# A change to a kernel

A Trainium2 kernel in raw Bass for eight cores. Each change is traced through the code before it is run; then its result is given, and at the end why.

## The inputs

From the reference program:

~~~python
kernel_name = 'mk_sandwich_d1_jaxref_1024_9a4362'
~~~

The reference program's inputs, by name, type and shape, before any split over the cores:

~~~text
L0_attn_x: float32 [8, 4096, 1024]
L0_attn_W_qkv: float32 [1024, 3072]
L0_attn_W_o: float32 [1024, 1024]
L0_ffn_w1: float32 [4096, 1024]
L0_ffn_b1: float32 [4096]
L0_ffn_w2: float32 [1024, 4096]
L0_ffn_b2: float32 [1024]
L0_ffn_gamma: float32 [1024]
L0_ffn_beta: float32 [1024]
~~~

## The kernel

This version passes the check below. Parts that the changes do not touch are left out, as marked.

~~~python
import numpy as np
import contextlib
import concourse.bass as bass
import concourse.mybir as mybir
from concourse.bass_utils import run_bass_kernel_spmd
F32 = mybir.dt.float32
BF16 = mybir.dt.bfloat16
FP8 = mybir.dt.float8e4
I32 = mybir.dt.int32
AF = mybir.ActivationFunctionType
ALU = mybir.AluOpType
AX = mybir.AxisListType
M32 = 12582912.0
EPS = 1e-5
D = 1024
HID = 4096
NWP = 32
def build(NT=4096):
    T = NT // 128
    assert T == 32
    nc = bass.Bass("TRN2", target_bir_lowering=False)
    x_h = nc.dram_tensor("x", [NT, D], F32, kind="ExternalInput").ap()
    wqkv_h = nc.dram_tensor("w_qkv", [D, 3 * D], F32, kind="ExternalInput").ap()
    wo_h = nc.dram_tensor("w_o", [D, D], F32, kind="ExternalInput").ap()
    w1_h = nc.dram_tensor("w1", [HID, D], F32, kind="ExternalInput").ap()
    b1_h = nc.dram_tensor("b1", [1, HID], F32, kind="ExternalInput").ap()
    w2_h = nc.dram_tensor("w2", [D, HID], F32, kind="ExternalInput").ap()
    b2_h = nc.dram_tensor("b2", [1, D], F32, kind="ExternalInput").ap()
    gamma_h = nc.dram_tensor("gamma", [1, D], F32, kind="ExternalInput").ap()
    beta_h = nc.dram_tensor("beta", [1, D], F32, kind="ExternalInput").ap()
    out_h = nc.dram_tensor("out", [NT, D], F32, kind="ExternalOutput").ap()
    x1_h = nc.dram_tensor("x1s", [NT, D], F32, kind="Internal").ap()
    es = contextlib.ExitStack()
    SB_BYTES = 212768
    arena = es.enter_context(nc.sbuf_tensor("arena", [128, SB_BYTES // 4], F32))
    base = (nc.sbuf_base - SB_BYTES + 31) // 32 * 32
    def at(name, off, shape, dt):
        return nc.alloc_sbuf_tensor_at(name, [128] + shape, dt, offset=base + off).ap()
    O_WQKV = 0
    O_WO = O_WQKV + 49152
    O_W1 = O_WO + 16384
    O_W2 = O_W1 + 32768
    O_X = O_W2 + 32768
    O_H1T = O_X + 16384
    O_H1F = O_H1T + 4096
    O_KT = O_H1F + 4096
    O_KF = O_KT + 4096
    O_QF = O_KF + 4096
    O_QT = O_QF + 4096
    O_V = O_QT + 2048
    O_Y = O_V + 2048
    O_SBD = O_Y + 2048
    O_SC = O_SBD + 2048
    O_KSQ = O_SC + 4096
    O_JUNK = O_KSQ + 4096
    O_PC = O_JUNK + 1024
    O_LT = O_PC + 16384
    O_WQT = O_LT + 4096
    O_MASK = O_WQT + 2048
    O_ONES = O_MASK + 256
    O_B1R = O_ONES + 512
    O_ST = O_B1R + 2048
    assert O_ST + 2048 <= SB_BYTES
    wqkv = at("wqkv", O_WQKV, [8, 3072], BF16)
    wo = at("wo", O_WO, [8, 1024], BF16)
    w1p = at("w1p", O_W1, [4, HID], BF16)
    w1q = w1p.bitcast(FP8).rearrange("p b (n e) -> p b n e", e=2)
    w2p = at("w2p", O_W2, [16, D], BF16)
    w2q = w2p.bitcast(FP8).rearrange("p b (n e) -> p b n e", e=2)
    kst = at("kst", O_W1, [8, 1024], F32)
    wost = at("wost", O_W2, [8, 1024], F32)
    xs = at("xs", O_X, [4, 1024], F32)
    h1t = at("h1t", O_H1T, [2, 1024], BF16)
    h1f = at("h1f", O_H1F, [2, 8, 128], BF16)
    kt = at("kt", O_KT, [2, 1024], BF16)
    kf = at("kf", O_KF, [2, 8, 128], BF16)
    qf = at("qf", O_QF, [2, 8, 128], BF16)
    qt = at("qt", O_QT, [1024], BF16)
    vt = at("vt", O_V, [1024], BF16)
    yf = at("yf", O_Y, [8, 128], BF16)
    sbd = at("sbd", O_SBD, [8, 128], BF16)
    scT = at("scT", O_SC, [2, 8, 128], BF16)
    ksq = at("ksq", O_KSQ, [1024], F32)
    junk = at("junk", O_JUNK, [512], BF16)
    pc = at("pc", O_PC, [4, 1024], F32)
    lt = at("lt", O_LT, [2, 1024], BF16)
    wqtp = at("wqtp", O_WQT, [2, 512], BF16)
    wqt = wqtp.bitcast(FP8).rearrange("p i (n e) -> p i n e", e=2)
    mask = at("mask", O_MASK, [128], BF16)
    ones = at("ones", O_ONES, [128], F32)
    b1r = at("b1r", O_B1R, [1024], BF16)
    st = at("st", O_ST, [512], F32)
    iid = at("iid", O_KSQ, [128], I32)
# ... lines 94 to 100 left out
    zb = at("zb", O_WQKV + 40960, [2, 1024], F32)
    gam = at("gam", O_PC, [1024], F32)
    bet = at("bet", O_PC + 4096, [1024], F32)
    b2b = at("b2b", O_PC + 8192, [1024], F32)
    h4 = at("h4", O_PC + 12288, [1024], F32)
    xq1t = [at("xq1t0", O_LT, [1152], BF16), at("xq1t1", O_KSQ, [1152], BF16)]
    xq1f = [at("xq1f0", O_H1T, [9, 128], BF16), at("xq1f1", O_H1F, [9, 128], BF16)]
    _sc = [0]
    def cols(n):
        a = _sc[0]
        _sc[0] += n
        assert _sc[0] <= 512
        return st[:, a:a + n]
    epsv, eps2v = cols(1), cols(1)
    bn1, mv1, sd1, r1, nb1 = cols(12), cols(4), cols(2), cols(2), cols(2)
# ... lines 116 to 120 left out
    acc1, acc2, tot = cols(NWP), cols(NWP), cols(2)
    wm, wms, th, nth = cols(2), cols(2), cols(2), cols(2)
# ... lines 123 to 125 left out
    def c1(ap, i):
        return ap[:, i:i + 1]
    PP = [es.enter_context(nc.psum_tensor(f"pp{i}", [128, 1024], F32)) for i in range(3)]
    PZ = es.enter_context(nc.psum_tensor("pz", [128, 1024], F32))
    PM = PZ[:, 0:512]
    PSS = PZ[:, 512:1024]
    def nK(t):
        return 0 if t == 0 else 3 + 7 * (t - 1)
    def nQ(t):
        return 1 if t == 0 else 3 + 7 * (t - 1) + 3
    def nV(t):
        return 2 if t == 0 else 3 + 7 * (t - 1) + 5
    def nSC(t, g):
        return 3 + 7 * t + 1 + g
    def nY(t):
        return 3 + 7 * t + 4
    def nWO(t):
        return 3 + 7 * t + 6
    def nF(t, s):
        if t == 0:
            return 3 + 7 * (T - 1) + (0, 3, 5, 7)[s]
        return 3 + 7 * T + 1 + 4 * (t - 1) + s
    def pair(n):
        return PP[n % 3]
    def half(n, h):
        return PP[n % 3][:, h * 512:(h + 1) * 512]
    def sem(name):
        return es.enter_context(nc.semaphore(name))
    s_fr = [sem(f"pair_emptied{i}") for i in range(3)]
    def emptied(n, h=1):
        return 2 * (n // 3) + 1 + h
    def before(n, h=1):
        return 2 * (n // 3) - 1 + h
# ... lines 159 to 163 left out
    s_qld, s_vld = sem("wq_loaded"), sem("wv_loaded")
    s_kc, s_osum, s_oc = sem("wk_centred"), sem("wo_summed"), sem("wo_centred")
# ... lines 166 to 170 left out
    s_sd2, s_bn3, s_sd3 = sem("ln2_sd"), sem("ln3_stats"), sem("ln3_sd")
    s_ksq, s_ksr, s_ksd = sem("k_squares"), sem("k_sums"), sem("k_sd")
    s_h1tp = [sem(f"h1_transposed{i}") for i in range(2)]
    s_ktp = [sem(f"k_transposed{i}") for i in range(2)]
    s_qtp = [sem(f"q_transposed{i}") for i in range(2)]
    s_K, s_Q, s_V = sem("pe_k"), sem("pe_q"), sem("pe_v")
    s_sc, s_Y, s_upd, s_wo = sem("pe_scores"), sem("pe_y"), sem("pe_state"), sem("pe_wo")
    s_S = sem("state_out")
    s_wld = [sem(f"piece_loaded{i}") for i in range(4)]
    s_abs, s_lt, s_q = sem("piece_summed"), sem("piece_lt"), sem("piece_quantized")
    s_wtp = [sem(f"piece_transposed{i}") for i in range(2)]
    s_tot, s_mm, s_th = sem("w_total"), sem("pe_w_mean"), sem("w_threshold")
    s_gbl = [sem(f"affine_loaded{i}") for i in range(3)]
    s_xq1 = sem("xq1")
    s_xq1tp = [sem(f"xq1_transposed{i}") for i in range(2)]
    s_f1, s_f2 = sem("pe_ffn1"), sem("pe_ffn2")
    s_xq2 = sem("xq2")
    s_xq2tp = [sem(f"xq2_transposed{i}") for i in range(4)]
    s_z, s_bn5, s_sd5, s_r5, s_zn, s_out = (sem("z_out"), sem("ln5_stats"), sem("ln5_sd"),
                                            sem("ln5_r"), sem("zn"), sem("out_ready"))
    plan = [[] for _ in range(T)]
    todo = ([("sum", 0, j) for j in range(NWP)], [("sum", 1, j) for j in range(NWP)],
            [("quant", 0, j) for j in range(NWP)] + [("quant", 1, j) for j in range(NWP)])
    for i in range(T):
        if i < 8:
            plan[i] = todo[0][4 * i:4 * i + 4]
        elif i < 16:
            plan[i] = todo[1][4 * (i - 8):4 * (i - 8) + 4] + todo[2][2 * (i - 9):2 * (i - 8)] * (i >= 9)
        else:
            plan[i] = todo[2][14 + 4 * (i - 16):18 + 4 * (i - 16)]
    pieces = [p for row in plan for p in row]
    assert len(pieces) == 4 * NWP
    place = {p: q for q, p in enumerate(pieces)}
    nsum = [sum(1 for p in pieces[:q] if p[0] == "sum") for q in range(len(pieces))]
    nqua = [sum(1 for p in pieces[:q] if p[0] == "quant") for q in range(len(pieces))]
    def piece_src(p):
        j = p[2]
        if p[1] == 0:
            return w1_h[j * 128:(j + 1) * 128, :]
        return (w2_h[(j // 4) * 128:(j // 4 + 1) * 128, :]
                .rearrange("p (e b n) -> p e b n", e=2, b=4)[:, :, j % 4, :])
    es.enter_context(nc.Block())
    def pe_program(PE):
        def proj(u, n, c0, sem_done):
            hf = h1f[:, u % 2]
            for h in range(2):
                if before(n, h) > 0:
                    PE.wait_ge(s_fr[n % 3], before(n, h))
                for kk in range(8):
                    if u == 0 and c0 == 1024 and h == 0:
                        PE.wait_ge(s_kc, kk + 1)
                    mi = PE.matmul(half(n, h), lhsT=hf[:, kk, :],
                                   rhs=wqkv[:, kk, c0 + h * 512:c0 + (h + 1) * 512],
                                   start=(kk == 0), stop=(kk == 7))
                mi.then_inc(sem_done, 1)
        def scores(t, g):
            n = nSC(t, g)
            PE.wait_ge(s_fr[n % 3], before(n))
            for h in range(8 * g, 8 * g + 8):
                par, j = h % 2, h // 2
                a = par * 512 + (j - 4 * g) * 128
                mi = PE.matmul(pair(n)[:, a:a + 128],
                               lhsT=kf[par * 64:par * 64 + 64, t % 2, j, :],
                               rhs=qf[par * 64:par * 64 + 64, t % 2, j, :],
                               start=True, stop=True, tile_position=(par * 64, 0),
                               skip_group_check=True)
            mi.then_inc(s_sc, 1)
        def attend(t):
            n = nY(t)
            PE.wait_ge(s_fr[n % 3], before(n))
            if t == 0:
                PE.wait_ge(s_S0, 1)
            else:
                PE.wait_ge(s_S, 2 * t)
            for j in range(8):
                PE.matmul(pair(n)[:, j * 128:(j + 1) * 128], lhsT=sbd[:, j, :],
                          rhs=qf[:, t % 2, j, :], start=(j % 4 == 0), stop=False,
                          skip_group_check=True)
            PE.wait_ge(s_fr[nV(t) % 3], emptied(nV(t)))
            for g in range(2):
                PE.wait_ge(s_fr[nSC(t, g) % 3], emptied(nSC(t, g)))
                for h in range(8 * g, 8 * g + 8):
                    par, j = h % 2, h // 2
                    mi = PE.matmul(pair(n)[par * 64:par * 64 + 64, j * 128:(j + 1) * 128],
                                   lhsT=vt[:, h * 64:(h + 1) * 64], rhs=scT[:, par, j, :],
                                   start=False, stop=True, tile_position=(0, par * 64),
                                   skip_group_check=True)
                mi.then_inc(s_Y, 1)
        def state(t):
            for h in range(16):
                par, j = h % 2, h // 2
                mi = PE.matmul(PSS[par * 64:par * 64 + 64, j * 64:(j + 1) * 64],
                               lhsT=kt[:, t % 2, h * 64:(h + 1) * 64],
                               rhs=vt[:, h * 64:(h + 1) * 64],
                               start=(t == 0 and h < 2), stop=True,
                               tile_position=(0, par * 64), skip_group_check=True)
            mi.then_inc(s_upd, 1)
        def out_proj(t):
            n = nWO(t)
            PE.wait_ge(s_fr[nY(t) % 3], emptied(nY(t)))
            for h in range(2):
                PE.wait_ge(s_fr[n % 3], before(n, h))
                for kk in range(8):
                    if t == 0 and h == 0:
                        PE.wait_ge(s_oc, kk + 1)
                    mi = PE.matmul(half(n, h), lhsT=yf[:, kk, :],
                                   rhs=wo[:, kk, h * 512:(h + 1) * 512],
                                   start=(kk == 0), stop=(kk == 7))
                mi.then_inc(s_wo, 1)
        def ffn1(t, slabs):
            xf = xq1f[t % 2]
            if 0 in slabs:
                PE.wait_ge(s_xq1tp[t % 2], 16 * (t // 2 + 1))
            for s in slabs:
                n = nF(t, s)
                PE.wait_ge(s_fr[n % 3], before(n))
                for h in range(2):
                    b = 2 * s + h
                    g = b % 4
                    PE.matmul(half(n, h), lhsT=xf[32 * g:32 * g + 4, 8, :],
                              rhs=b1r[32 * g:32 * g + 4, (b // 4) * 512:(b // 4) * 512 + 512],
                              start=True, stop=False, tile_position=(32 * g, 0),
                              skip_group_check=True)
            for s in slabs:
                n = nF(t, s)
                for h in range(2):
                    c0 = (2 * s + h) * 512
                    for kk in range(8):
                        mi = PE.matmul(half(n, h), lhsT=xf[:, kk, :],
                                       rhs=w1q[:, kk % 4, c0:c0 + 512, kk // 4],
                                       start=False, stop=(kk == 7), skip_group_check=True)
                mi.then_inc(s_f1, 1)
        def ffn2(t):
            for h in range(2):
                if t >= 1:
                    PE.wait_ge(s_z, 2 * (t - 1) + h + 1)
                for kk in range(32):
                    if h == 0 and kk % 8 == 0:
                        PE.wait_ge(s_xq2tp[kk // 8], 16 * (t + 1))
                    mi = PE.matmul(PZ[:, h * 512:(h + 1) * 512], lhsT=xq2f[:, t % 2, kk, :],
                                   rhs=w2q[:, kk % 16, h * 512:(h + 1) * 512, kk // 16],
                                   start=(kk == 0), stop=(kk == 31))
                mi.then_inc(s_f2, 1)
        PE.wait_ge(s_cst, 1)
        for i in range(-1, T):
            t, u = i, i + 1
            if u < T:
                PE.wait_ge(s_h1tp[u % 2], 16 * (u // 2 + 1))
                proj(u, nK(u), 1024, s_K)
            else:
                PE.wait_ge(s_wtp[0], 16 * NWP)
                PE.wait_ge(s_wtp[1], 16 * NWP)
                PE.wait_ge(s_b1r, 16 * 16)
                ffn1(0, [0])
            if t >= 0:
                PE.wait_ge(s_ktp[t % 2], 16 * (t // 2 + 1))
                PE.wait_ge(s_qtp[t % 2], 16 * (t // 2 + 1))
                scores(t, 0)
                scores(t, 1)
            if u < T:
                if u == 0:
                    PE.wait_ge(s_qld, 16)
                proj(u, nQ(u), 0, s_Q)
            else:
                ffn1(0, [1])
            if t >= 0:
                attend(t)
                if t < T - 1:
                    state(t)
            if u < T:
                if u == 0:
                    PE.wait_ge(s_vld, 16)
                proj(u, nV(u), 2048, s_V)
            else:
                ffn1(0, [2])
            if i in (8, 16):
                k = i // 8 - 1
                PE.wait_ge(s_tot, k + 1)
                PE.matmul(PM[:, k:k + 1], lhsT=ones[:], rhs=c1(tot, k), start=True,
                          stop=True, skip_group_check=True).then_inc(s_mm, 1)
            if t >= 0:
                out_proj(t)
        ffn1(0, [3])
        for t in range(T):
            if t + 1 < T:
                ffn1(t + 1, [0, 1])
                ffn1(t + 1, [2, 3])
            ffn2(t)
    def dve_program(V):
        def ln1(t):
            xb = xs[:, t % 4]
            V.wait_ge(s_xld[t % 4], 16 * (t // 4 + 1))
            V.bn_stats(out=bn1[:, 0:6], in_=xb[:, 0:512])
            V.bn_stats(out=bn1[:, 6:12], in_=xb[:, 512:1024])
            V.drain()
            V.bn_aggr(out=mv1[:, 2 * (t % 2):2 * (t % 2) + 2], in_=bn1[:]).then_inc(s_bn1, 1)
        def ln1_r(t):
            p = t % 2
            V.wait_ge(s_sd1, t + 1)
            V.reciprocal(out=c1(r1, p), in_=c1(sd1, p))
            V.drain()
            V.tensor_scalar(out=c1(nb1, p), in0=c1(mv1, 2 * p), scalar1=c1(r1, p),
                            scalar2=-1.0, op0=ALU.mult, op1=ALU.mult).then_inc(s_r1, 1)
        def x1(t):
            n = nWO(t)
            xb = xs[:, t % 4]
            V.wait_ge(s_sd2, t + 1)
            V.reciprocal(out=r2, in_=c1(sd2, t % 2))
            V.drain()
            for h in range(2):
                V.scalar_tensor_tensor(out=xb[:, h * 512:(h + 1) * 512], in0=half(n, h),
                                       scalar=r2, in1=xb[:, h * 512:(h + 1) * 512],
                                       op0=ALU.mult, op1=ALU.add).then_inc(s_fr[n % 3], 1)
        def ln3(t):
            xb = xs[:, t % 4]
            V.drain()
            V.bn_stats(out=bn3[:, 0:6], in_=xb[:, 0:512])
            V.bn_stats(out=bn3[:, 6:12], in_=xb[:, 512:1024])
            V.drain()
            V.bn_aggr(out=mv3[:, 2 * t:2 * t + 2], in_=bn3[:]).then_inc(s_bn3, 1)
        def masks(t):
            if t >= 1:
                V.wait_ge(s_Y, 2 * t)
            for g in range(2):
                n = nSC(t, g)
                V.wait_ge(s_sc, 2 * t + g + 1)
                V.tensor_tensor(
                    out=scT[:, :, 4 * g:4 * g + 4, :],
                    in0=pair(n).rearrange("p (a j n) -> p a j n", a=2, j=4),
                    in1=mask[:].unsqueeze(1).unsqueeze(1).broadcast_to([128, 2, 4, 128]),
                    op=ALU.mult).then_inc(s_fr[n % 3], 2)
        def k_sums(t):
            V.wait_ge(s_ksq, t + 1)
            V.tensor_reduce(out=khs, in_=ksq[:].rearrange("p (h e) -> p h e", e=64),
                            axis=AX.X, op=ALU.add).then_inc(s_ksr, 1)
        def v_scaled(t):
            n = nV(t)
            V.wait_ge(s_ksd, t + 1)
            V.reciprocal(out=rk, in_=ksd)
            V.drain()
            V.wait_ge(s_V, 2 * t + 2)
            V.tensor_tensor(out=vt[:].rearrange("p (h e) -> p h e", e=64),
                            in0=pair(n).rearrange("p (h e) -> p h e", e=64),
                            in1=rk.unsqueeze(-1).broadcast_to([128, 16, 64]),
                            op=ALU.mult).then_inc(s_fr[n % 3], 2)
        def quant_piece(p):
            q = place[p]
            j = nqua[q]
            V.wait_ge(s_lt, j + 1)
            if j >= 2:
                V.wait_ge(s_wtp[j % 2], 16 * (j // 2))
            V.scalar_tensor_tensor(out=wqt[:, j % 2].rearrange("p n e -> p e n"),
                                   in0=pc[:, q % 4].rearrange("p (e n) -> p e n", e=2),
                                   scalar=c1(th, p[1]),
                                   in1=lt[:, j % 2].rearrange("p (e n) -> p e n", e=2),
                                   op0=ALU.is_gt, op1=ALU.subtract,
                                   saturate=False).then_inc(s_q, 1)
        def w_total(k):
            V.wait_ge(s_abs, NWP * (k + 1))
            V.tensor_reduce(out=c1(tot, k), in_=(acc1, acc2)[k], axis=AX.X,
                            op=ALU.add).then_inc(s_tot, 1)
        def w_threshold(k):
            V.wait_ge(s_mm, k + 1)
            V.tensor_scalar(out=c1(wm, k), in0=PM[:, k:k + 1], scalar1=1.0 / (D * HID),
                            scalar2=EPS, op0=ALU.mult, op1=ALU.max)
            V.drain()
            V.tensor_scalar(out=c1(wms, k), in0=c1(wm, k), scalar1=1.0 / 127.0,
                            scalar2=None, op0=ALU.mult)
            V.tensor_scalar(out=c1(th, k), in0=c1(wm, k), scalar1=0.5, scalar2=None,
                            op0=ALU.mult)
            V.tensor_scalar(out=c1(nth, k), in0=c1(wm, k), scalar1=-0.5, scalar2=None,
                            op0=ALU.mult)
            V.drain().then_inc(s_th, 1)
        def front_a(t):
            V.wait_ge(s_xld[t % 4], 16 * ((T + t) // 4 + 1))
            if t == 0:
                V.wait_ge(s_gbl[0], 16)
                V.wait_ge(s_gbl[1], 16)
            if t < 2:
                V.memset(xq1t[t][:, 1024:1152], 0.0)
            V.scalar_tensor_tensor(out=h4[:], in0=xs[:, t % 4], scalar=c1(mv3, 2 * t),
                                   in1=gam[:], op0=ALU.subtract, op1=ALU.mult)
            V.drain()
            V.scalar_tensor_tensor(out=h4[:], in0=h4[:], scalar=c1(c3, t), in1=bet[:],
                                   op0=ALU.mult, op1=ALU.add)
# ... lines 456 to 482 left out
        def absmax(t, s):
            n = nF(t, s)
            V.wait_ge(s_fr[n % 3], emptied(n))
            V.tensor_reduce(out=c1(amq, s), in_=gsb[:, s * 1024:(s + 1) * 1024], axis=AX.X,
                            op=ALU.max, apply_absolute_value=True)
# ... lines 488 to 523 left out
        def ln5_r(t):
            p = t % 2
            V.wait_ge(s_sd5, t + 1)
            V.reciprocal(out=c1(r5, p), in_=c1(sd5, p))
            V.drain()
            V.tensor_scalar(out=c1(nb5, p), in0=c1(mv5, 2 * p), scalar1=c1(r5, p),
                            scalar2=-1.0, op0=ALU.mult, op1=ALU.mult).then_inc(s_r5, 1)
        def final(t):
            V.wait_ge(s_zn, t + 1)
            V.tensor_tensor(out=xs[:, t % 4], in0=zb[:, t % 2], in1=xs[:, t % 4],
                            op=ALU.add).then_inc(s_out, 1)
# ... lines 535 to 540 left out
        V.tensor_scalar(out=mask[:], in0=iid[:], scalar1=0, scalar2=None, op0=ALU.is_ge)
# ... lines 542 to 556 left out
        V.tensor_copy(out=b1hi[:], in_=b1w[:])
        V.drain()
        V.tensor_tensor(out=b1lo[:], in0=b1w[:], in1=b1hi[:], op=ALU.subtract)
        V.drain().then_inc(s_b1s, 1)
        for i in range(-1, T + 1):
# ... lines 562 to 564 left out
            if 0 <= t - 1 < T:
                x1(t - 1)
            if f < T:
                ln1_r(f)
            if 0 <= t - 1 < T:
                ln3(t - 1)
            if t == 8 or t == 16:
                w_total(t // 8 - 1)
            if t == 9 or t == 17:
                w_threshold(t // 8 - 1)
            if 0 <= t < T:
                if t == 0:
                    V.wait_ge(s_b1r, 16 * 16)
                    V.memset(sbd[:], 0.0).then_inc(s_S0, 1)
                masks(t)
            if u < T:
                k_sums(u)
            if 0 <= t - 1 < T:
                V.wait_ge(s_sd3, t)
                V.reciprocal(out=c1(c3, t - 1), in_=c1(sd3, (t - 1) % 2))
            now = [p for p in plan[t] if p[0] == "quant"] if 0 <= t < T else []
            for p in now[:2]:
                quant_piece(p)
            if u < T:
                v_scaled(u)
            for p in now[2:]:
                quant_piece(p)
            if T - 2 <= t < T:
                front_a(f - T)
# ... lines 594 to 617 left out
    def act_program(A):
        def ln1_sd(t):
            p = t % 2
            A.wait_ge(s_bn1, t + 1)
            A.activation(out=c1(sd1, p), in_=c1(mv1, 2 * p + 1), func=AF.Sqrt,
                         bias=epsv).then_inc(s_sd1, 1)
        def h1(t):
            A.wait_ge(s_r1, t + 1)
            if t >= 2:
                A.wait_ge(s_h1tp[t % 2], 16 * (t // 2))
            A.activation(out=h1t[:, t % 2], in_=xs[:, t % 4], func=AF.Identity,
                         scale=c1(r1, t % 2), bias=c1(nb1, t % 2)).then_inc(s_h1, 1)
        def ln2_sd(t):
            n = nWO(t)
            A.wait_ge(s_wo, 2 * t + 1)
            A.activation(out=junk[:], in_=half(n, 0), func=AF.Square, accum_out=c1(ssq, 0))
            A.drain()
            A.activation(out=b0, in_=c1(ssq, 0), func=AF.Identity, scale=1.0 / D, bias=epsv)
            A.wait_ge(s_wo, 2 * t + 2)
            A.activation(out=junk[:], in_=half(n, 1), func=AF.Square, accum_out=c1(ssq, 1))
            A.drain()
            A.activation(out=c1(sd2, t % 2), in_=c1(ssq, 1), func=AF.Sqrt, scale=1.0 / D,
                         bias=b0).then_inc(s_sd2, 1)
        def ln3_sd(t):
            A.wait_ge(s_bn3, t + 1)
            A.activation(out=c1(sd3, t % 2), in_=c1(mv3, 2 * t + 1), func=AF.Sqrt,
                         scale=1.0 + EPS, bias=eps2v).then_inc(s_sd3, 1)
        def k_out(t):
            n = nK(t)
            if t >= 2:
                A.wait_ge(s_upd, t - 1)
                A.wait_ge(s_ktp[t % 2], 16 * (t // 2))
            for h in range(2):
                A.wait_ge(s_K, 2 * t + h + 1)
                A.copy(out=kt[:, t % 2, h * 512:(h + 1) * 512],
                       in_=half(n, h)).then_inc(s_fr[n % 3], 1)
            A.drain()
            if t >= 1:
                A.wait_ge(s_ksr, t)
            A.activation(out=ksq[:], in_=kt[:, t % 2], func=AF.Square).then_inc(s_ksq, 1)
        def q_out(t):
            n = nQ(t)
            if t >= 1:
                A.wait_ge(s_qtp[(t - 1) % 2], 16 * ((t - 1) // 2 + 1))
            for h in range(2):
                A.wait_ge(s_Q, 2 * t + h + 1)
                A.copy(out=qt[:, h * 512:(h + 1) * 512],
                       in_=half(n, h)).then_inc(s_fr[n % 3], 1)
        def k_sd(t):
            A.wait_ge(s_ksr, t + 1)
            A.activation(out=ksd, in_=khs, func=AF.Sqrt, scale=1.0 / 64,
                         bias=epsv).then_inc(s_ksd, 1)
        def y_out(t):
            n = nY(t)
            for h in range(2):
                A.wait_ge(s_Y, 2 * t + h + 1)
                A.copy(out=yf[:, 4 * h:4 * h + 4, :],
                       in_=half(n, h).rearrange("p (j n) -> p j n", n=128)
                       ).then_inc(s_fr[n % 3], 1)
        def state_out(t):
            A.wait_ge(s_upd, t + 1)
            for par in range(2):
                pp = slice(par * 64, par * 64 + 64)
                A.copy(out=sbd[pp, :, par * 64:par * 64 + 64],
                       in_=PSS[pp, :].rearrange("p (j e) -> p j e", e=64)).then_inc(s_S, 1)
        def piece_sum(p):
            q = place[p]
            A.wait_ge(s_wld[q % 4], 16 * (q // 4 + 1))
            A.activation(out=pc[:, q % 4], in_=pc[:, q % 4], func=AF.Abs,
                         accum_out=c1((acc1, acc2)[p[1]], p[2])).then_inc(s_abs, 1)
        def gelu(t, s):
            n = nF(t, s)
            A.wait_ge(s_f1, 4 * t + s + 1)
            if t >= 1:
                A.wait_ge(s_xq2, 4 * (t - 1) + s + 1)
            A.activation(out=gsb[:, s * 1024:(s + 1) * 1024], in_=pair(n)[:], func=AF.Gelu,
                         scale=c1(dq1, t % 2)).then_inc(s_fr[n % 3], 2)
        def ln5_sd(t):
            p = t % 2
            A.wait_ge(s_bn5, t + 1)
            A.activation(out=c1(sd5, p), in_=c1(mv5, 2 * p + 1), func=AF.Sqrt,
                         bias=epsv).then_inc(s_sd5, 1)
        def zn(t):
            p = t % 2
            A.wait_ge(s_r5, t + 1)
            A.activation(out=zb[:, p], in_=zb[:, p], func=AF.Identity, scale=c1(r5, p),
                         bias=c1(nb5, p)).then_inc(s_zn, 1)
# ... lines 705 to 707 left out
        for i in range(-1, T):
            t, u, f = i, i + 1, i + 2
            if t >= 1:
                ln2_sd(t - 1)
            if f < T:
                ln1_sd(f)
            if u < T:
                k_out(u)
            if f < T:
                h1(f)
            if t >= 1:
                ln3_sd(t - 1)
            if u == T:
                gelu(0, 0)
            now = [p for p in plan[t] if p[0] == "sum"] if t >= 0 else []
            if t == 0:
                A.wait_ge(s_b1r, 16 * 16)
                for kk in range(8):
                    A.wait_ge(s_old[kk], 16)
                    A.activation(out=wojk[:], in_=wost[:, kk], func=AF.Identity,
                                 scale=-1.0 / D, accum_out=c1(nmo, kk)).then_inc(s_osum, 1)
                    A.drain()
            for p in now[:1]:
                piece_sum(p)
            if u < T:
                q_out(u)
                k_sd(u)
            else:
                gelu(0, 1)
            if t >= 0:
                y_out(t)
            if 0 <= t < T - 1:
                state_out(t)
            for p in now[1:]:
                piece_sum(p)
            if u == T:
                gelu(0, 2)
        ln2_sd(T - 1)
        ln3_sd(T - 1)
        gelu(0, 3)
        for t in range(T + 1):
            if t >= 1:
# ... lines 750 to 757 left out
    def sp_program(SP):
        def rows(ap, t):
            return ap[t * 128:(t + 1) * 128, :]
        for t in range(2):
            SP.dma_start(out=xs[:, t], in_=rows(x_h, t)).then_inc(s_xld[t], 16)
        for kk in range(8):
            SP.dma_start(out=kst[:, kk],
                         in_=wqkv_h[kk * 128:(kk + 1) * 128, 1024:2048]).then_inc(s_kld[kk], 16)
        SP.wait_ge(s_cst, 1)
        for g in range(4):
            SP.dma_start(out=b1w[32 * g:32 * g + 1].rearrange("p (c n) -> p c n", c=2),
                         in_=b1_h.rearrange("o (c g n) -> o c g n", c=2, g=4)[:, :, g, :]
                         ).then_inc(s_b1, 16)
        SP.wait_ge(s_h1, 1)
        SP.dma_start_transpose(out=h1f[:, 0], in_=h1t[:, 0]).then_inc(s_h1tp[0], 16)
        SP.dma_start(out=xs[:, 2], in_=rows(x_h, 2)).then_inc(s_xld[2], 16)
        SP.wait_ge(s_h1, 2)
        SP.dma_start_transpose(out=h1f[:, 1], in_=h1t[:, 1]).then_inc(s_h1tp[1], 16)
        SP.wait_ge(s_b1s, 1)
        for g in range(4):
            for r in range(4):
                SP.dma_start(out=b1r[32 * g + r:32 * g + r + 1],
                             in_=(b1hi, b1hi, b1lo, b1lo)[r][32 * g:32 * g + 1]
                             ).then_inc(s_b1r, 16)
        for i in range(-1, T):
            t, u, f = i, i + 1, i + 2
            if t >= 1:
                n = nWO(t - 1)
                SP.wait_ge(s_fr[n % 3], emptied(n))
                SP.dma_start(out=rows(x1_h, t - 1), in_=xs[:, (t - 1) % 4]
                             ).then_inc(s_xst[(t - 1) % 4], 16)
            if u < T:
                SP.wait_ge(s_fr[nK(u) % 3], emptied(nK(u)))
                if u >= 2:
                    SP.wait_ge(s_sc, 2 * (u - 1))
                SP.dma_start_transpose(out=kf[:, u % 2], in_=kt[:, u % 2]
                                       ).then_inc(s_ktp[u % 2], 16)
            if 2 <= f < T:
                SP.wait_ge(s_h1, f + 1)
                SP.wait_ge(s_V, 2 * (f - 1))
                SP.dma_start_transpose(out=h1f[:, f % 2], in_=h1t[:, f % 2]
                                       ).then_inc(s_h1tp[f % 2], 16)
            if t >= 0:
                x = t + 3
                if t >= 1:
                    SP.wait_ge(s_xst[x % 4], 16 * ((t - 1) // 4 + 1))
                    SP.wait_ge(s_bn3, t)
                SP.dma_start(out=xs[:, x % 4], in_=rows(x_h, x) if x < T else rows(x1_h, x - T)
                             ).then_inc(s_xld[x % 4], 16)
            if u < T:
                SP.wait_ge(s_fr[nQ(u) % 3], emptied(nQ(u)))
                if u >= 2:
                    SP.wait_ge(s_Y, 2 * (u - 1))
                SP.dma_start_transpose(out=qf[:, u % 2], in_=qt[:]).then_inc(s_qtp[u % 2], 16)
            for p in plan[t] if t >= 0 else []:
                if p[0] == "quant":
                    j = nqua[place[p]]
                    SP.wait_ge(s_q, j + 1)
                    if p[1] == 0:
                        SP.dma_start_transpose(out=w1p[:, :, p[2] * 128:(p[2] + 1) * 128],
                                               in_=wqtp[:, j % 2]).then_inc(s_wtp[j % 2], 16)
                    else:
                        c, b = p[2] // 4, p[2] % 4
                        SP.dma_start_transpose(out=w2p[:, 4 * b:4 * b + 4, c * 128:(c + 1) * 128],
                                               in_=wqtp[:, j % 2]).then_inc(s_wtp[j % 2], 16)
            if t >= T - 2:
                SP.wait_ge(s_xq1, t - (T - 2) + 1)
                SP.dma_start_transpose(out=xq1f[t % 2], in_=xq1t[t % 2]
                                       ).then_inc(s_xq1tp[t % 2], 16)
        n = nWO(T - 1)
        SP.wait_ge(s_fr[n % 3], emptied(n))
        SP.dma_start(out=rows(x1_h, T - 1), in_=xs[:, (T - 1) % 4]
                     ).then_inc(s_xst[(T - 1) % 4], 16)
        SP.wait_ge(s_xst[(T - 1) % 4], 16 * ((T - 1) // 4 + 1))
        SP.wait_ge(s_bn3, T)
        SP.dma_start(out=xs[:, 3], in_=rows(x1_h, 3)).then_inc(s_xld[3], 16)
        for s in range(4):
            SP.wait_ge(s_xq2, s + 1)
# ... lines 836 to 864 left out
    def pool_program(GP):
        GP.iota(out=iid[:], pattern=[[1, 128]], base=0, channel_multiplier=-1)
        GP.drain().then_inc(s_iota, 1)
        wsrc = wqkv_h.rearrange("(c p) n -> p c n", p=128)
        GP.dma_start(out=wqkv[:, :, 0:1024], in_=wsrc[:, :, 0:1024]).then_inc(s_qld, 16)
        GP.dma_start(out=wqkv[:, :, 2048:3072], in_=wsrc[:, :, 2048:3072]).then_inc(s_vld, 16)
        GP.wait_ge(s_qld, 16)
        for kk in range(8):
            GP.dma_start(out=wost[:, kk], in_=wo_h[kk * 128:(kk + 1) * 128, :]
                         ).then_inc(s_old[kk], 16)
        for kk in range(8):
            GP.wait_ge(s_osum, kk + 1)
            GP.tensor_scalar(out=wo[:, kk], in0=wost[:, kk], scalar1=c1(nmo, kk),
                             scalar2=None, op0=ALU.add).then_inc(s_oc, 1)
        def below(p):
            q = place[p]
            j = nqua[q]
            GP.wait_ge(s_th, p[1] + 1)
            GP.wait_ge(s_wld[q % 4], 16 * (q // 4 + 1))
            if j >= 2:
                GP.wait_ge(s_q, j - 1)
            GP.tensor_scalar(out=lt[:, j % 2], in0=pc[:, q % 4], scalar1=c1(nth, p[1]),
                             scalar2=None, op0=ALU.is_lt).then_inc(s_lt, 1)
        for q, p in enumerate(pieces):
            if q >= 4:
                o = pieces[q - 4]
                if o[0] == "sum":
                    GP.wait_ge(s_abs, nsum[q - 4] + 1)
                else:
                    GP.wait_ge(s_q, nqua[q - 4] + 1)
            dst = pc[:, q % 4]
            if p[1] == 1:
                dst = dst.rearrange("p (e n) -> p e n", e=2)
            GP.dma_start(out=dst, in_=piece_src(p)).then_inc(s_wld[q % 4], 16)
            if q >= 2 and pieces[q - 2][0] == "quant":
                below(pieces[q - 2])
        below(pieces[-2])
        below(pieces[-1])
        GP.wait_ge(s_q, 2 * NWP)
        for k, (dst, src) in enumerate(((gam, gamma_h), (bet, beta_h), (b2b, b2_h))):
            GP.dma_start(out=dst[:], in_=src.partition_broadcast(128)).then_inc(s_gbl[k], 16)
    pe_program(nc.tensor)
    dve_program(nc.vector)
    act_program(nc.scalar)
    sp_program(nc.sync)
    pool_program(nc.gpsimd)
    es.close()
    return nc
def kernel(L0_attn_x, L0_attn_W_qkv, L0_attn_W_o, L0_ffn_w1, L0_ffn_b1,
           L0_ffn_w2, L0_ffn_b2, L0_ffn_gamma, L0_ffn_beta):
# ... lines 915 to 931 left out
~~~

## The check

Each version is built for the chip and then run in the instruction-level simulator with its race detector on. The run must end, and the outputs must be finite and agree with the reference within bounds. A version can fail by a data race, a semaphore race, a deadlock, NaN or inf, wrong values, a read of memory that it has not written, or a refusal by the build. The simulator fills memory that was never written with NaN and refuses most reads of bytes that still belong to an earlier tile.

## Change 1, to the kernel above

~~~diff
--- before.py
+++ after.py
@@ -42,7 +42,7 @@
     O_W2 = O_W1 + 32768
     O_X = O_W2 + 32768
     O_H1T = O_X + 16384
-    O_H1F = O_H1T + 4096
+    O_H1F = O_H1T + 2048
     O_KT = O_H1F + 4096
     O_KF = O_KT + 4096
     O_QF = O_KF + 4096
@@ -56,7 +56,7 @@
     O_PC = O_JUNK + 1024
     O_LT = O_PC + 16384
     O_WQT = O_LT + 4096
-    O_MASK = O_WQT + 2048
+    O_MASK = O_WQT + 4096
     O_ONES = O_MASK + 256
     O_B1R = O_ONES + 512
     O_ST = O_B1R + 2048
@@ -70,7 +70,7 @@
     kst = at("kst", O_W1, [8, 1024], F32)
     wost = at("wost", O_W2, [8, 1024], F32)
     xs = at("xs", O_X, [4, 1024], F32)
-    h1t = at("h1t", O_H1T, [2, 1024], BF16)
+    h1t = at("h1t", O_H1T, [1024], BF16)
     h1f = at("h1f", O_H1F, [2, 8, 128], BF16)
     kt = at("kt", O_KT, [2, 1024], BF16)
     kf = at("kf", O_KF, [2, 8, 128], BF16)
@@ -84,7 +84,7 @@
     junk = at("junk", O_JUNK, [512], BF16)
     pc = at("pc", O_PC, [4, 1024], F32)
     lt = at("lt", O_LT, [2, 1024], BF16)
-    wqtp = at("wqtp", O_WQT, [2, 512], BF16)
+    wqtp = at("wqtp", O_WQT, [4, 512], BF16)
     wqt = wqtp.bitcast(FP8).rearrange("p i (n e) -> p i n e", e=2)
     mask = at("mask", O_MASK, [128], BF16)
     ones = at("ones", O_ONES, [128], F32)
@@ -104,7 +104,7 @@
     b2b = at("b2b", O_PC + 8192, [1024], F32)
     h4 = at("h4", O_PC + 12288, [1024], F32)
     xq1t = [at("xq1t0", O_LT, [1152], BF16), at("xq1t1", O_KSQ, [1152], BF16)]
-    xq1f = [at("xq1f0", O_H1T, [9, 128], BF16), at("xq1f1", O_H1F, [9, 128], BF16)]
+    xq1f = [at("xq1f0", O_WQT, [9, 128], BF16), at("xq1f1", O_H1F, [9, 128], BF16)]
     _sc = [0]
     def cols(n):
         a = _sc[0]
@@ -132,18 +132,18 @@
     def nK(t):
         return 0 if t == 0 else 3 + 7 * (t - 1)
     def nQ(t):
-        return 1 if t == 0 else 3 + 7 * (t - 1) + 3
+        return 1 if t == 0 else 3 + 7 * (t - 1) + 1
     def nV(t):
-        return 2 if t == 0 else 3 + 7 * (t - 1) + 5
+        return 2 if t == 0 else 3 + 7 * (t - 1) + 4
     def nSC(t, g):
-        return 3 + 7 * t + 1 + g
+        return 3 + 7 * t + 2 + g
     def nY(t):
-        return 3 + 7 * t + 4
+        return 3 + 7 * t + 5
     def nWO(t):
         return 3 + 7 * t + 6
     def nF(t, s):
         if t == 0:
-            return 3 + 7 * (T - 1) + (0, 3, 5, 7)[s]
+            return 3 + 7 * (T - 1) + (0, 1, 4, 7)[s]
         return 3 + 7 * T + 1 + 4 * (t - 1) + s
     def pair(n):
         return PP[n % 3]
@@ -178,7 +178,7 @@
     s_S = sem("state_out")
     s_wld = [sem(f"piece_loaded{i}") for i in range(4)]
     s_abs, s_lt, s_q = sem("piece_summed"), sem("piece_lt"), sem("piece_quantized")
-    s_wtp = [sem(f"piece_transposed{i}") for i in range(2)]
+    s_wtp = [sem(f"piece_transposed{i}") for i in range(4)]
     s_tot, s_mm, s_th = sem("w_total"), sem("pe_w_mean"), sem("w_threshold")
     s_gbl = [sem(f"affine_loaded{i}") for i in range(3)]
     s_xq1 = sem("xq1")
@@ -188,16 +188,21 @@
     s_xq2tp = [sem(f"xq2_transposed{i}") for i in range(4)]
     s_z, s_bn5, s_sd5, s_r5, s_zn, s_out = (sem("z_out"), sem("ln5_stats"), sem("ln5_sd"),
                                             sem("ln5_r"), sem("zn"), sem("out_ready"))
+    gap = 12
+    line = [("sum", 0, j) for j in range(NWP)] + [("sum", 1, j) for j in range(gap)]
+    for j in range(NWP - gap):
+        line += [("sum", 1, gap + j), ("quant", 0, j)]
+    line += [("quant", 0, j) for j in range(NWP - gap, NWP)]
+    line += [("quant", 1, j) for j in range(NWP)]
+    cost = {"sum": 1.0, "quant": 1.75}
+    share = sum(cost[p[0]] for p in line) / (T - 2)
     plan = [[] for _ in range(T)]
-    todo = ([("sum", 0, j) for j in range(NWP)], [("sum", 1, j) for j in range(NWP)],
-            [("quant", 0, j) for j in range(NWP)] + [("quant", 1, j) for j in range(NWP)])
-    for i in range(T):
-        if i < 8:
-            plan[i] = todo[0][4 * i:4 * i + 4]
-        elif i < 16:
-            plan[i] = todo[1][4 * (i - 8):4 * (i - 8) + 4] + todo[2][2 * (i - 9):2 * (i - 8)] * (i >= 9)
-        else:
-            plan[i] = todo[2][14 + 4 * (i - 16):18 + 4 * (i - 16)]
+    spent = 0.0
+    for p in line:
+        plan[min(int(spent / share), T - 3)].append(p)
+        spent += cost[p[0]]
+    last_sum = [max(i for i in range(T) if ("sum", k, NWP - 1) in plan[i]) for k in range(2)]
+    assert all(p[0] == "sum" or last_sum[p[1]] + 2 <= i for i in range(T) for p in plan[i])
     pieces = [p for row in plan for p in row]
     assert len(pieces) == 4 * NWP
     place = {p: q for q, p in enumerate(pieces)}
@@ -211,9 +216,9 @@
                 .rearrange("p (e b n) -> p e b n", e=2, b=4)[:, :, j % 4, :])
     es.enter_context(nc.Block())
     def pe_program(PE):
-        def proj(u, n, c0, sem_done):
+        def proj(u, n, c0, sem_done, halves=(0, 1)):
             hf = h1f[:, u % 2]
-            for h in range(2):
+            for h in halves:
                 if before(n, h) > 0:
                     PE.wait_ge(s_fr[n % 3], before(n, h))
                 for kk in range(8):
@@ -318,15 +323,10 @@
                 PE.wait_ge(s_h1tp[u % 2], 16 * (u // 2 + 1))
                 proj(u, nK(u), 1024, s_K)
             else:
-                PE.wait_ge(s_wtp[0], 16 * NWP)
-                PE.wait_ge(s_wtp[1], 16 * NWP)
+                for k in range(4):
+                    PE.wait_ge(s_wtp[k], 16 * 2 * NWP // 4)
                 PE.wait_ge(s_b1r, 16 * 16)
                 ffn1(0, [0])
-            if t >= 0:
-                PE.wait_ge(s_ktp[t % 2], 16 * (t // 2 + 1))
-                PE.wait_ge(s_qtp[t % 2], 16 * (t // 2 + 1))
-                scores(t, 0)
-                scores(t, 1)
             if u < T:
                 if u == 0:
                     PE.wait_ge(s_qld, 16)
@@ -334,20 +334,27 @@
             else:
                 ffn1(0, [1])
             if t >= 0:
+                PE.wait_ge(s_ktp[t % 2], 16 * (t // 2 + 1))
+                PE.wait_ge(s_qtp[t % 2], 16 * (t // 2 + 1))
+                scores(t, 0)
+                scores(t, 1)
+            if u < T:
+                if u == 0:
+                    PE.wait_ge(s_vld, 16)
+                proj(u, nV(u), 2048, s_V, (0,))
+            else:
+                ffn1(0, [2])
+            if t >= 0:
                 attend(t)
                 if t < T - 1:
                     state(t)
             if u < T:
-                if u == 0:
-                    PE.wait_ge(s_vld, 16)
-                proj(u, nV(u), 2048, s_V)
-            else:
-                ffn1(0, [2])
-            if i in (8, 16):
-                k = i // 8 - 1
-                PE.wait_ge(s_tot, k + 1)
-                PE.matmul(PM[:, k:k + 1], lhsT=ones[:], rhs=c1(tot, k), start=True,
-                          stop=True, skip_group_check=True).then_inc(s_mm, 1)
+                proj(u, nV(u), 2048, s_V, (1,))
+            for k in range(2):
+                if t == last_sum[k] + 1:
+                    PE.wait_ge(s_tot, k + 1)
+                    PE.matmul(PM[:, k:k + 1], lhsT=ones[:], rhs=c1(tot, k), start=True,
+                              stop=True, skip_group_check=True).then_inc(s_mm, 1)
             if t >= 0:
                 out_proj(t)
         ffn1(0, [3])
@@ -417,9 +424,9 @@
             q = place[p]
             j = nqua[q]
             V.wait_ge(s_lt, j + 1)
-            if j >= 2:
-                V.wait_ge(s_wtp[j % 2], 16 * (j // 2))
-            V.scalar_tensor_tensor(out=wqt[:, j % 2].rearrange("p n e -> p e n"),
+            if j >= 4:
+                V.wait_ge(s_wtp[j % 4], 16 * (j // 4))
+            V.scalar_tensor_tensor(out=wqt[:, j % 4].rearrange("p n e -> p e n"),
                                    in0=pc[:, q % 4].rearrange("p (e n) -> p e n", e=2),
                                    scalar=c1(th, p[1]),
                                    in1=lt[:, j % 2].rearrange("p (e n) -> p e n", e=2),
@@ -568,10 +575,14 @@
                 ln1_r(f)
             if 0 <= t - 1 < T:
                 ln3(t - 1)
-            if t == 8 or t == 16:
-                w_total(t // 8 - 1)
-            if t == 9 or t == 17:
-                w_threshold(t // 8 - 1)
+            for k in range(2):
+                if t == last_sum[k] + 1:
+                    w_total(k)
+                if t == last_sum[k] + 2:
+                    w_threshold(k)
+            now = [p for p in plan[t] if p[0] == "quant"] if 0 <= t < T else []
+            for p in now[:1]:
+                quant_piece(p)
             if 0 <= t < T:
                 if t == 0:
                     V.wait_ge(s_b1r, 16 * 16)
@@ -582,8 +593,7 @@
             if 0 <= t - 1 < T:
                 V.wait_ge(s_sd3, t)
                 V.reciprocal(out=c1(c3, t - 1), in_=c1(sd3, (t - 1) % 2))
-            now = [p for p in plan[t] if p[0] == "quant"] if 0 <= t < T else []
-            for p in now[:2]:
+            for p in now[1:2]:
                 quant_piece(p)
             if u < T:
                 v_scaled(u)
@@ -623,9 +633,9 @@
                          bias=epsv).then_inc(s_sd1, 1)
         def h1(t):
             A.wait_ge(s_r1, t + 1)
-            if t >= 2:
-                A.wait_ge(s_h1tp[t % 2], 16 * (t // 2))
-            A.activation(out=h1t[:, t % 2], in_=xs[:, t % 4], func=AF.Identity,
+            if t >= 1:
+                A.wait_ge(s_h1tp[(t - 1) % 2], 16 * ((t - 1) // 2 + 1))
+            A.activation(out=h1t[:], in_=xs[:, t % 4], func=AF.Identity,
                          scale=c1(r1, t % 2), bias=c1(nb1, t % 2)).then_inc(s_h1, 1)
         def ln2_sd(t):
             n = nWO(t)
@@ -651,7 +661,7 @@
                 A.wait_ge(s_K, 2 * t + h + 1)
                 A.copy(out=kt[:, t % 2, h * 512:(h + 1) * 512],
                        in_=half(n, h)).then_inc(s_fr[n % 3], 1)
-            A.drain()
+        def k_square(t):
             if t >= 1:
                 A.wait_ge(s_ksr, t)
             A.activation(out=ksq[:], in_=kt[:, t % 2], func=AF.Square).then_inc(s_ksq, 1)
@@ -713,13 +723,16 @@
                 ln1_sd(f)
             if u < T:
                 k_out(u)
+            else:
+                gelu(0, 0)
             if f < T:
                 h1(f)
+            else:
+                A.drain()
+            if u < T:
+                k_square(u)
             if t >= 1:
                 ln3_sd(t - 1)
-            if u == T:
-                gelu(0, 0)
-            now = [p for p in plan[t] if p[0] == "sum"] if t >= 0 else []
             if t == 0:
                 A.wait_ge(s_b1r, 16 * 16)
                 for kk in range(8):
@@ -727,15 +740,17 @@
                     A.activation(out=wojk[:], in_=wost[:, kk], func=AF.Identity,
                                  scale=-1.0 / D, accum_out=c1(nmo, kk)).then_inc(s_osum, 1)
                     A.drain()
+            if u < T:
+                q_out(u)
+            else:
+                gelu(0, 1)
+            now = [p for p in plan[t] if p[0] == "sum"] if t >= 0 else []
             for p in now[:1]:
                 piece_sum(p)
-            if u < T:
-                q_out(u)
-                k_sd(u)
-            else:
-                gelu(0, 1)
             if t >= 0:
                 y_out(t)
+            if u < T:
+                k_sd(u)
             if 0 <= t < T - 1:
                 state_out(t)
             for p in now[1:]:
@@ -769,10 +784,10 @@
                          in_=b1_h.rearrange("o (c g n) -> o c g n", c=2, g=4)[:, :, g, :]
                          ).then_inc(s_b1, 16)
         SP.wait_ge(s_h1, 1)
-        SP.dma_start_transpose(out=h1f[:, 0], in_=h1t[:, 0]).then_inc(s_h1tp[0], 16)
+        SP.dma_start_transpose(out=h1f[:, 0], in_=h1t[:]).then_inc(s_h1tp[0], 16)
         SP.dma_start(out=xs[:, 2], in_=rows(x_h, 2)).then_inc(s_xld[2], 16)
         SP.wait_ge(s_h1, 2)
-        SP.dma_start_transpose(out=h1f[:, 1], in_=h1t[:, 1]).then_inc(s_h1tp[1], 16)
+        SP.dma_start_transpose(out=h1f[:, 1], in_=h1t[:]).then_inc(s_h1tp[1], 16)
         SP.wait_ge(s_b1s, 1)
         for g in range(4):
             for r in range(4):
@@ -795,7 +810,7 @@
             if 2 <= f < T:
                 SP.wait_ge(s_h1, f + 1)
                 SP.wait_ge(s_V, 2 * (f - 1))
-                SP.dma_start_transpose(out=h1f[:, f % 2], in_=h1t[:, f % 2]
+                SP.dma_start_transpose(out=h1f[:, f % 2], in_=h1t[:]
                                        ).then_inc(s_h1tp[f % 2], 16)
             if t >= 0:
                 x = t + 3
@@ -815,11 +830,11 @@
                     SP.wait_ge(s_q, j + 1)
                     if p[1] == 0:
                         SP.dma_start_transpose(out=w1p[:, :, p[2] * 128:(p[2] + 1) * 128],
-                                               in_=wqtp[:, j % 2]).then_inc(s_wtp[j % 2], 16)
+                                               in_=wqtp[:, j % 4]).then_inc(s_wtp[j % 4], 16)
                     else:
                         c, b = p[2] // 4, p[2] % 4
                         SP.dma_start_transpose(out=w2p[:, 4 * b:4 * b + 4, c * 128:(c + 1) * 128],
-                                               in_=wqtp[:, j % 2]).then_inc(s_wtp[j % 2], 16)
+                                               in_=wqtp[:, j % 4]).then_inc(s_wtp[j % 4], 16)
             if t >= T - 2:
                 SP.wait_ge(s_xq1, t - (T - 2) + 1)
                 SP.dma_start_transpose(out=xq1f[t % 2], in_=xq1t[t % 2]
~~~

### Trace

1. The diff, hunk by hunk.
   - `O_H1F` moves down 2048 bytes and `O_MASK` sits 2048 further above `O_WQT` (WQT is now 4096 bytes).
   - `h1t` becomes one slot, `wqtp` four slots; `xq1f0` moves from `O_H1T` to `O_WQT`.
   - PSUM pair order changes: within block t, K=0, Q=1, SC=2 and 3, V=4, Y=5, WO=6. `nF(0,s)` follows with (0,1,4,7).
   - `s_wtp` grows to four semaphores.
   - `plan` is rebuilt by a cost share, with `last_sum` and an assertion.
   - PE: `proj` takes `halves`; Q comes before the scores, and V is split around `attend` and `state`. The mean matmul sits at `last_sum[k] + 1`.
   - DVE: `quant_piece` uses j % 4; `w_total` and `w_threshold` follow `last_sum`; `now[:1]` moves ahead of `masks(t)`.
   - ACT: `h1` waits for the previous transpose; `k_square` is split from `k_out`, with a drain only when `f >= T`; `q_out` comes before the first sum; `k_sd` comes after `y_out`.
   - SP: transposes read `h1t[:]` and `wqtp[:, j % 4]`.

2. Space. The change is -2048 from h1t and +2048 at WQT, so `O_ST` is unchanged. `xq1f0` needs 9*128*2 = 2304 bytes, inside the 4096 of WQT. This fits.

3. Pair numbering. Block t holds offsets 0 to 6 once each, and `nF(0,·)` takes the offsets 0, 1 and 4 that K, Q and V of a block T would take, and then 7. The last, 3+7*31+7 = 227, equals 3+7T, and `nF(1,0)` is 228. PE meets the pairs in the order K, Q, SC0, SC1, V half 0, Y, V half 1, WO. Pairs n and n+3 share a slot: Y (5) reuses SC0's slot (2), and WO (6) reuses SC1's (3). No number is doubled.

4. Single `h1t`. ACT at i writes h1(i+2) after waiting for the transpose of h1(i+1), which SP issues in its iteration i-1 behind `s_V >= 2*i`. PE finishes V(i) in its iteration i-1, and `k_out(i+1)`, earlier on ACT, already needs that transpose through K. At i = -1, h1(1) waits `s_h1tp[0] >= 16`, issued after `s_h1 >= 1`. The start of ACT's program (lines 705 to 707) is left out. No cycle appears in the printed lines.

5. The plan by numbers. Total cost is 64*1.0 + 64*1.75 = 176, so share = 176/30 = 5.8667. The first 44 entries are sums, so `spent` equals the index.
   - Index 31 (last sum of w1): 31/5.8667 = 5.28, row 5, so `last_sum[0]` = 5.
   - Index 41: 6.99, row 6. Index 42: 7.16; 43: 7.33; 44 (sum 1,12): 7.50, all row 7.
   - Index 45 (quant 0,0): spent 45, 7.67, row 7. Index 46 (sum 1,13): spent 46.75, 7.97, row 7.
   - Index 47 (quant 0,1): spent 47.75, 8.14, row 8.
   - The last w2 sum has spent 96.25, row 16; the first w2 quant has spent 120, row 20.

   Row 7 is therefore [42 sum, 43 sum, 44 sum, 45 quant, 46 sum]. The assertion needs 5+2 <= 7 and 16+2 <= 20, and holds.

6. Threshold for row 7. `w_total(0)` runs on DVE at t = 6, PE multiplies at t = 6, and `w_threshold(0)` runs at t = 7 just before the first quant. `GP.wait_ge(s_th, 1)` can be met.

7. Can DVE take quant 45 at t = 7 before `masks(7)`? `quant_piece` opens with `V.wait_ge(s_lt, j + 1)`, here `s_lt >= 1`. That increment comes from `below(pieces[45])` on Pool, issued in the loop at q = 47 by `if q >= 2 and pieces[q - 2][0] == "quant"`. Earlier in the same trip, o = pieces[43] is a sum, so Pool runs `GP.wait_ge(s_abs, nsum[43] + 1)`, which is `s_abs >= 44`. All of pieces 0 to 43 are sums, so that value requires piece 43 to be summed.

8. When does ACT sum piece 43? At t = 7, `now` = [42, 43, 44, 46]. `now[:1]` is piece 42 alone, bringing `s_abs` to 43. Next come `y_out(7)`, `k_sd(8)` and `state_out(7)`, and only then `now[1:]`, which begins with piece 43. `y_out(7)` waits `s_Y >= 15`, the first increment of `attend(7)`.

9. Can `attend(7)` finish its first group without `masks(7)`? Before the `scT` matmuls it runs `PE.wait_ge(s_fr[nSC(t, g) % 3], emptied(nSC(t, g)))`. For g = 0, n = 3+49+2 = 54, slot 0, and emptied is 2*18+2 = 38. Earlier pairs in slot 0 (0 to 51, 18 of them) give at most 36. The last two come from `.then_inc(s_fr[n % 3], 2)` in `masks(7)`; the slot's next user is pair 57, Y(7) itself, emptied later. So `attend(7)` needs `masks(7)`.

10. The cycle closes. DVE holds quant 45 ahead of `masks(7)`; quant 45 needs Pool's `below`; Pool needs `s_abs` at 44; ACT needs `s_Y` at 15; PE needs `masks(7)`. Every link is program order on one queue or a wait with a single source. The old DVE order ran the masks before any quant, so the move of `now[:1]` creates the cycle. It does not depend on timing.

11. The `k_square` drain. The copies write `kt`, then `h1` runs, then Square reads `kt`; `h1`'s waits do not prove the copies complete. On the Vector engine the Trainium skill's VectorE page says one intervening operation removes the stale read. For this ScalarE copy pair the skill does not say. The point stays open and is only possible.

12. `xq1f0` over `wqtp`. At t = 30 SP waits `s_xq1 >= 1` and writes slots 0, 1 and part of 2. Transposes 60 to 62 read those slots, and the last DVE wait on `s_wtp` covers only up to 59; PE's full wait comes at i = 31. `s_gbl` follows `s_q >= 64`, which is the quantized write, not the transpose's read. The skill's DMA page says nothing orders DMAs across the 16 engines, so this is a possible race, unless `front_b`, which is left out, or SP's own waits order it. It lies at i = 30, far after t = 7.

13. Ranking. The hang at t = 7 is certain on every schedule and stops the run long before the `wqtp` reuse. The unordered `kt` read is met earlier, but is only possible. The forecast is a deadlock, with DVE stuck on `s_lt`, Pool on `s_abs`, ACT on `s_Y` and PE on `s_fr[0]`.

Verdict before the run: it deadlocks (chance of passing: 3 in 100).

### Result

The version failed with a data race.

~~~text
RaceCondition: Single-core race (core 0)
READ(kt_52) without proper synchronization with prior op WRITE(kt_52) which is Activation instruction #4, but this READ is only synchronized with Activation instructions through #3.
Prior Instruction I-12845 : ACT TensorCopy out=[dt.bfloat16@kt_52_set:[[2048, 128], [1, 512]]] in=[dt.float32@pp0_set:[[1024, 128], [1, 512]]]  update:S[pair_emptied0]++1
Current Instruction I-12851 : ACT Activation out=[dt.float32@ksq_60_set:[[1024, 128], [1, 1024]]] in=[dt.bfloat16@kt_52_set:[[2048, 128], [1, 1024]], 0, 1, 0] func=ActivationFunctionType.Square  update:S[k_squares]++1
~~~

## Trying a fix

Step 11: the read of `kt_52` is the Square, I-12851; the write, Activation instruction #4, is copy I-12845, and ordering reaches only #3. `k_square` needs a drain. Steps 7 to 10 name a further fault, row 7's early quant, and step 12 a possible one, SP's missing `s_wtp` waits.

~~~diff
--- before.py
+++ after.py
@@ -582,5 +582,6 @@
                     w_threshold(k)
             now = [p for p in plan[t] if p[0] == "quant"] if 0 <= t < T else []
-            for p in now[:1]:
+            early = [p for p in now[:1] if pieces[place[p] - 2] not in plan[t]]
+            for p in early:
                 quant_piece(p)
             if 0 <= t < T:
@@ -594,5 +595,5 @@
                 V.wait_ge(s_sd3, t)
                 V.reciprocal(out=c1(c3, t - 1), in_=c1(sd3, (t - 1) % 2))
-            for p in now[1:2]:
+            for p in now[len(early):2]:
                 quant_piece(p)
             if u < T:
@@ -663,4 +664,5 @@
                        in_=half(n, h)).then_inc(s_fr[n % 3], 1)
         def k_square(t):
+            A.drain()
             if t >= 1:
                 A.wait_ge(s_ksr, t)
@@ -838,4 +840,6 @@
             if t >= T - 2:
                 SP.wait_ge(s_xq1, t - (T - 2) + 1)
+                for k in range(3):
+                    SP.wait_ge(s_wtp[k], 16 * 2 * NWP // 4)
                 SP.dma_start_transpose(out=xq1f[t % 2], in_=xq1t[t % 2]
                                        ).then_inc(s_xq1tp[t % 2], 16)
~~~

The drain completes both copies before Square. Quant 45 moves behind `masks(7)`, because piece 43 shares its row; later rows start with a quant whose piece two places back lies in an earlier row, so they stay early. Each awaited `s_wtp` reaches 16 x 16 = 256 from transposes issued by row 29, so SP cannot hang there. No space changes. The remaining risk is an ordering in left-out lines that the moved gelu or PSUM numbers disturb. Chance of passing: 82 in 100.

The patched version passed the check.

The pass bears out the `kt` cause. The drain cures it but over-orders slightly: Square also waits for `h1`, where waiting on the copies' `s_fr` increments would do. Only row 7 loses its early quant. "later rows start with a quant" is false: row 11 starts with sum piece 60, though quant 61 stays early. No run tested the quant or `s_wtp` hunk alone, and the patched version was not run on a chip.

## Why change 1 failed

In the passing kernel, the `A.drain()` in `k_out` protected the pair. The deciding rule comes from the message: issue order on ACT does not complete an earlier write. The Trainium skill's VectorE page says AWS's compiler likewise treats a same-engine read-after-write as needing a semaphore. Harm on a chip is unclear: the page measured one intervening DVE operation removing stale reads, not an intervening ACTIVATE.

The trace in hindsight. Step 11 reached the right lines but closed on "The point stays open and is only possible", and step 13 ranked it below the hang. It treated an intervening `h1` as perhaps enough, from a stale-read measurement on another engine. Following `h1`'s `s_r1` wait back through `s_sd1` reaches only `ln1_sd(f)`, issued before the copies; its `s_h1tp` wait covers only an older transpose. No printed wait covers the copies, and u = 0 comes long before t = 7.

The cycle of steps 7 to 10 recounts correctly, but no run reached it: the race stopped the first check, and the patched version moves quant 45 behind `masks(7)`.

For step 12, a later write follows an earlier read within one ring, but ring order alone does nothing for packets on different DMA engines. The added `s_wtp` waits make that order explicit at t = 30. The try adds them, but step 12 left open whether the reuse is already ordered. The pass does not show whether the check would have reported a race without them.

To carry over. When a drain between a ScalarE write and a later ScalarE read is moved or removed, trace each remaining wait back to the last ACT instruction it proves complete; an instruction in between is no such proof to this checker.
